# A change to a kernel

A Trainium2 kernel in raw Bass for eight cores. Each change is traced through the code before it is run; then its result is given, and at the end why.

## The inputs

The reference program's inputs, by name, type and shape, before any split over the cores:

~~~text
L0_attn_a_x: float32 [8, 2048, 1024]
L0_attn_a_W_in: float32 [1024, 4096]
L0_attn_a_conv_w: float32 [2048, 1, 4]
L0_attn_a_W_x: float32 [2048, 32]
L0_attn_a_W_dt: float32 [16, 2048]
L0_attn_a_b_dt: float32 [2048]
L0_attn_a_W_Bp: float32 [16, 2048]
L0_attn_a_D_param: float32 [2048]
L0_attn_a_W_out: float32 [2048, 1024]
L0_attn_b_W: float32 [2048, 1024]
L0_ffn_w_gate: int32 [3072, 1024]
L0_ffn_w_up: int32 [3072, 1024]
L0_ffn_w_down: int32 [1024, 3072]
~~~

## The kernel

This version passes the check below. Parts that the changes do not touch are left out, as marked.

~~~python
import math
import numpy as np
import ml_dtypes
import concourse.bass as bass
import concourse.mybir as mybir
from concourse.bass_utils import run_bass_kernel_spmd
F32 = mybir.dt.float32
BF16 = mybir.dt.bfloat16
I32 = mybir.dt.int32
AF = mybir.ActivationFunctionType
ALU = mybir.AluOpType
AX = mybir.AxisListType
P = 128
D = 1024
ND = 8
DI = 2048
NCI = 16
L = 2048
NT = 16
H = 3072
NH = 24
TCM = 512
NKM = L // TCM
NPAIR = NKM * 8
TCF = 512
NKF = L // TCF
EPS = 1e-5
BASE = 16512
TH_MIN = 1.0 - 2.0 * math.exp(-1e-4)
TH_MAX = 1.0 - 2.0 / math.e
def blocks(view, off, step, n, inner):
    return bass.AP(view.tensor, view.offset + off,
                   [list(view.ap[0]), [step, n], [1, inner]])
def build_nc():
    nc = bass.Bass("TRN2", target_bir_lowering=False)
    x_ext = nc.dram_tensor("x", [L, D], F32, kind="ExternalInput")
    w_in = nc.dram_tensor("w_in", [16 * P, 2048], F32, kind="ExternalInput")
    conv_wt = nc.dram_tensor("conv_wt", [P, 64], F32, kind="ExternalInput")
    w_x = nc.dram_tensor("w_x", [P, NCI * 48], F32, kind="ExternalInput")
    w_dt = nc.dram_tensor("w_dt", [17, DI], F32, kind="ExternalInput")
    w_bp = nc.dram_tensor("w_bp", [16, DI], F32, kind="ExternalInput")
    d_par = nc.dram_tensor("d_par", [P, 16], F32, kind="ExternalInput")
    w_out = nc.dram_tensor("w_out", [P, NCI * D], F32, kind="ExternalInput")
    wt_at = nc.dram_tensor("wt_at", [D, 2048], F32, kind="ExternalInput")
    wgu_i = nc.dram_tensor("wgu_i", [H, 2048], I32, kind="ExternalInput")
    wd_i = nc.dram_tensor("wd_i", [H, D], I32, kind="ExternalInput")
    ident_e = nc.dram_tensor("ident", [P, P], BF16, kind="ExternalInput")
    mask_e = nc.dram_tensor("mask", [P, P], F32, kind="ExternalInput")
    out_ext = nc.dram_tensor("out", [L, D], F32, kind="ExternalOutput")
    xs1 = nc.dram_tensor("xs1", [L, D], F32)
    xs2 = nc.dram_tensor("xs2", [L, D], F32)
    xs3 = nc.dram_tensor("xs3", [L, D], F32)
    wgu_c = nc.dram_tensor("wgu_c", [H, 2048], BF16)
    wd_c = nc.dram_tensor("wd_c", [H, D], BF16)
    def sb(name, off, cols, dt, rows=P):
        return nc.alloc_sbuf_tensor_at(name, [rows, cols], dt, offset=off)
    ident = sb("ident_s", BASE, 128, BF16)
    mask = sb("mask_s", BASE + 256, 128, F32)
    convw = sb("convw", BASE + 768, 64, F32)
    dpar = sb("dpar", BASE + 1024, 16, F32)
    carry = sb("carry", BASE + 1088, 16, F32)
    eps = sb("eps", BASE + 1152, 4, F32)
    ehalf = sb("ehalf", BASE + 1184, 4, F32)
    halo = sb("halo", BASE + 1216, 64, BF16)
    whl = sb("whl", BASE + 1344, 128, BF16)
    bns = sb("bns", BASE + 1632, 24, F32)
    fmv = sb("fmv", BASE + 1728, 8, F32)
    fsd = sb("fsd", BASE + 1760, 8, F32)
    frstd = sb("frstd", BASE + 1792, 8, F32)
    fnmr = sb("fnmr", BASE + 1824, 8, F32)
    amv = sb("amv", BASE + 1856, 32, F32)
    asd = sb("asd", BASE + 1984, 16, F32)
    arstd = sb("arstd", BASE + 2048, 16, F32)
    anmr = sb("anmr", BASE + 2112, 16, F32)
    aonepr = sb("aonepr", BASE + 2176, 16, F32)
    m4 = sb("m4", BASE + 2240, 8, F32)
    nmax = sb("nmax", BASE + 2272, 16, F32)
    rsum = sb("rsum", BASE + 2336, 16, F32)
    recip = sb("recip", BASE + 2400, 16, F32)
    F0 = BASE + 2560
    win = sb("win", F0, 32768, BF16)
    wout = sb("wout", F0 + 65536, 16384, BF16)
    xnt = [sb(f"xnt{i}", F0 + 98304 + i * 8192, 4096, BF16) for i in range(2)]
    u = sb("u", F0 + 114688, 8192, BF16)
    yb = sb("yb", F0 + 131072, 8192, BF16)
    th = [sb(f"th{i}", F0 + 147456 + i * 4096, 1024, F32) for i in range(2)]
    ub = [sb(f"ub{i}", F0 + 155648 + i * 4096, 1024, F32) for i in range(2)]
    diag = [sb(f"diag{i}", F0 + 163840 + i * 4096, 2048, BF16) for i in range(2)]
    xcr = [sb(f"xcr{i}", F0 + 172032 + i * 2080, 1040, BF16) for i in range(2)]
    sz = [sb(f"sz{i}", F0 + 176192 + i * 2048, 1024, BF16) for i in range(2)]
    xnb = [sb(f"xnb{i}", F0 + 180288 + i * 2048, 1024, BF16) for i in range(2)]
    wx = sb("wx", F0 + 184384, NCI * 48, BF16)
    xp = sb("xp", F0 + 185920, 512, BF16, rows=48)
    wdb = sb("wdb", F0 + 186944, 2048, BF16, rows=48)
    xt = [sb(f"xt{i}", F0 + 191040 + i * 4096, 1024, F32) for i in range(4)]
    win_stage = [sb(f"win_stage{i}", F0 + o, 2048, F32)
                 for i, o in enumerate((131072, 139264, 147456, 155648))]
    wgu = [sb(f"wgu{i}", F0 + i * 4096, 2048, BF16) for i in range(NH)]
    fxnt = xnt
    wd = [sb(f"wd{i}", F0 + 114688 + i * 2048, 1024, BF16) for i in range(NH)]
    hsb = [sb(f"hsb{i}", F0 + (163840 if i < 8 else 168000) + i * 1024, 512, BF16)
           for i in range(NH)]
    gs = [sb(f"gs{i}", F0 + 172032 + i * 2048, 512, F32) for i in range(2)]
    fxn = [sb(f"fxn{i}", F0 + 192576 + i * 2048, 1024, BF16) for i in range(2)]
    xr = [sb(f"xr{i}", F0 + 196672 + i * 4096, 1024, F32) for i in range(3)]
    wt = [sb(f"wt{i}", F0 + i * 16384, 8192, BF16) for i in range(2)]
    axnt = sb("axnt", F0 + 32768, 16384, BF16)
    kt = sb("kt", F0 + 65536, 16384, BF16)
    vt = sb("vt", F0 + 114688, 16384, BF16)
    probs = [sb(f"probs{i}", F0 + 147456 + i * 4096, 2048, BF16) for i in range(2)]
    probt = [sb(f"probt{i}", F0 + 155648 + i * 4096, 2048, BF16) for i in range(2)]
    ar = [sb("ar0", F0 + 106496, 1024, F32), sb("ar1", F0 + 110592, 1024, F32),
          sb("ar2", F0 + 172032, 1024, F32)]
    axn = [sb(f"axn{i}", F0 + 192576 + i * 2048, 1024, BF16) for i in range(2)]
    cr = [sb(f"cr{i}", F0 + o, 1024, F32)
          for i, o in enumerate((163840, 167936, 176192, 180288, 184384, 188480))] + ar
    ps_s = nc.alloc_psum_tensor("ps_s", [P, 4096], F32)
    psb = [ps_s[:, i * 512:(i + 1) * 512] for i in range(8)]
    tb = [psb[i].bitcast(BF16) for i in range(8)]
    def S(name):
        return nc.alloc_semaphore(name)
    d_const, d_mask, d_wx, d_wdb, d_wout = (S("d_const"), S("d_mask"), S("d_wx"), S("d_wdb"),
                                           S("d_wout"))
    d_win = [S(f"d_win{i}") for i in range(4)]
    d_wz = [S(f"d_wz{i}") for i in range(8)]
    d_x = [S(f"d_x{i}") for i in range(4)]
    d_mst = [S(f"d_mst{i}") for i in range(4)]
    d_wgc, d_wdc = S("d_wgc"), S("d_wdc")
    d_wgu = [S(f"d_wgu{i}") for i in range(8)]
    d_wd = [S(f"d_wd{i}") for i in range(8)]
    d_xr = [S(f"d_xr{i}") for i in range(3)]
    d_fst = [S(f"d_fst{i}") for i in range(3)]
    d_ar = [S(f"d_ar{i}") for i in range(3)]
    d_wt = [S(f"d_wt{i}") for i in range(2)]
    d_cr = [S(f"d_cr{i}") for i in range(9)]
    d_ast = [S(f"d_ast{i}") for i in range(9)]
    m_tr, m_xcmm, m_cv, m_zmm = S("m_tr"), S("m_xcmm"), S("m_cv"), S("m_zmm")
    m_xp, m_db, m_wo = S("m_xp"), S("m_db"), S("m_wo")
    m_sd, m_xcev, m_u, m_sz, m_th, m_a = (S("m_sd"), S("m_xcev"), S("m_u"), S("m_sz"),
                                          S("m_th"), S("m_a"))
    m_init, m_wincast, m_mv, m_xn, m_xnt = (S("m_init"), S("m_wincast"), S("m_mv"), S("m_xn"),
                                            S("m_xnt"))
    m_xpe, m_ub, m_clip, m_scan, m_y, m_res = (S("m_xpe"), S("m_ub"), S("m_clip"), S("m_scan"),
                                               S("m_y"), S("m_res"))
    m_diag, m_g = S("m_diag"), S("m_g")
    f_mv, f_sd, f_xn, f_tr, f_xnt = S("f_mv"), S("f_sd"), S("f_xn"), S("f_tr"), S("f_xnt")
    f_umm, f_silu, f_h = S("f_umm"), S("f_silu"), S("f_h")
    f_dn, f_res = S("f_dn"), S("f_res")
    a_mv, a_sd, a_st, a_xn, a_tr, a_xnt = (S("a_mv"), S("a_sd"), S("a_st"), S("a_xn"),
                                           S("a_tr"), S("a_xnt"))
    a_kmm, a_vmm, a_kev, a_vev = S("a_kmm"), S("a_vmm"), S("a_kev"), S("a_vev")
    a_sc, a_nmax, a_exp, a_xpn = S("a_sc"), S("a_nmax"), S("a_exp"), S("a_xpn")
    a_ptr, a_ptev, a_av, a_x3 = S("a_ptr"), S("a_ptev"), S("a_av"), S("a_x3")
    ptg = [sum((q + 8) // 8 for q in range(qi)) for qi in range(NT + 1)]
    def normed_in(f, c):
        return c in ((2, 3), (1, 2, 3))[f]
    LN2 = 8
    def ln_of(f, c, tt):
        return (LN2 + c * 4 if f else (c - 2) * 4) + tt
    ring = []
    for f in range(2):
        for c in range(NKF):
            if normed_in(f, c + 1):
                ring += [(f, "ln", c + 1, tt) for tt in range(4)]
            ring += [(f, "res", c, tt) for tt in range(4)]
    ring_at = {key: r for r, key in enumerate(ring)}
    stores = {}
    n_st = [0, 0, 0]
    for r, key in enumerate(ring):
        if key[1] == "res":
            n_st[r % 3] += 1
            stores[key] = n_st[r % 3]
    def tile_of(f, c, tt):
        return (f * NKF + c) * 4 + tt
    def stored(f, c):
        out = {}
        for cc in range(c + 1):
            for tt in range(4):
                r = ring_at[(f, "res", cc, tt)]
                out[r % 3] = stores[(f, "res", cc, tt)]
        return sorted(out.items())
    X_LN = (1, 2, 3, 5, 7, 9)
    X_RES = (4, 6, 8, 10)
    def sp_program(e):
        def load_gate_up(f, hi):
            n = f * NH + hi
            if n >= 8:
                e.wait_ge(d_wgu[n % 8], 16 * (n // 8))
            e.dma_start(wgu[hi][:], wgu_c[hi * P:(hi + 1) * P, :]).then_inc(d_wgu[n % 8], 16)
        def load_down(f, hi):
            n = f * NH + hi
            if n >= 8:
                e.wait_ge(d_wd[n % 8], 16 * (n // 8))
            e.dma_start(wd[hi][:], wd_c[hi * P:(hi + 1) * P, :]).then_inc(d_wd[n % 8], 16)
        def load_x(f, kind, c, tt):
            r = ring_at[(f, kind, c, tt)]
            if r >= 3:
                pf, pkind, pc, ptt = ring[r - 3]
                if pkind == "ln":
                    e.wait_ge(f_xn, ln_of(pf, pc, ptt) + 1)
                else:
                    e.wait_ge(d_fst[r % 3], 16 * stores[ring[r - 3]])
            t = c * 4 + tt
            src = xs1 if f == 0 else xs3
            e.dma_start(xr[r % 3][:], src[t * P:(t + 1) * P, :]).then_inc(d_xr[r % 3], 16)
        def load_chunk(f, c):
            if normed_in(f, c + 1):
                for tt in range(4):
                    load_x(f, "ln", c + 1, tt)
            for tt in range(4):
                load_x(f, "res", c, tt)
        def load_a(t):
            if t >= 3:
                e.wait_ge(a_xn, t - 2)
            e.dma_start(ar[t % 3][:], xs2[t * P:(t + 1) * P, :]).then_inc(d_ar[t % 3], 16)
        def load_core(q):
            if q >= 9:
                e.wait_ge(d_ast[q % 9], 16 * (q // 9))
            if q in (9, 10, 11, 12):
                e.wait_ge(f_xn, LN2 + q - 9 + 1)
            e.dma_start(cr[q % 9][:], xs2[q * P:(q + 1) * P, :]).then_inc(d_cr[q % 9], 16)
        for tt in range(2, 4):
            e.dma_start(xt[tt][:], x_ext[tt * P:(tt + 1) * P, :]).then_inc(d_x[tt], 16)
        e.dma_start(dpar[:], d_par[:]).then_inc(d_const, 16)
        for g in range(8):
            if g >= 4:
                e.wait_ge(m_wincast, g - 3)
            e.dma_start(win_stage[g % 4][:], w_in[g * P:(g + 1) * P, :]).then_inc(d_win[g % 4], 16)
        e.dma_start(mask[:], mask_e[:]).then_inc(d_mask, 16)
        for k in range(NKM):
            for tt in range(4):
                if k == 0:
                    e.wait_ge(m_xn, 4 + tt + 1)
                else:
                    e.wait_ge(d_mst[tt], 16 * k)
                t = 4 * ((k + 2) % 4) + tt
                src = x_ext if k < 2 else xs1
                e.dma_start(xt[tt][:], src[t * P:(t + 1) * P, :]).then_inc(d_x[tt], 16)
            for tt in range(4):
                e.wait_ge(m_xn, 4 * (k + 2) + tt + 1)
                t = 4 * k + tt
                e.dma_start(xt[tt][:], x_ext[t * P:(t + 1) * P, :]).then_inc(d_x[tt], 16)
            if k == 2:
                e.wait_ge(m_xcmm, NPAIR)
                e.wait_ge(d_wgc, 16 * NH)
                for hi in range(8):
                    load_gate_up(0, hi)
            elif k == 3:
                e.wait_ge(m_zmm, NPAIR)
                for hi in range(8, 16):
                    load_gate_up(0, hi)
            for tt in range(4):
                t = 4 * k + tt
                e.wait_ge(m_res, t + 1)
                e.dma_start(xs1[t * P:(t + 1) * P, :], xt[tt][:]).then_inc(d_mst[tt], 16)
        e.wait_ge(m_wo, NT)
        e.wait_ge(m_res, NT)
        e.wait_ge(m_g, NPAIR)
        for hi in range(16, NH):
            load_gate_up(0, hi)
        e.wait_ge(d_wdc, 16 * NH)
        for hi in range(NH):
            load_down(0, hi)
        for tt in range(4):
            e.wait_ge(d_mst[tt], 16 * NKM)
        for c in range(NKF - 1):
            load_chunk(0, c)
        for tt in range(3):
            load_x(0, "res", 3, tt)
        e.wait_ge(f_h, 4 * NH)
        for slot, n in stored(0, 2):
            e.wait_ge(d_fst[slot], 16 * n)
        for t in range(3):
            load_a(t)
        load_x(0, "res", 3, 3)
        for t in range(3, 12):
            load_a(t)
        for slot, n in stored(0, 3):
            e.wait_ge(d_fst[slot], 16 * n)
        for t in range(12, NT):
            load_a(t)
        for q in range(6):
            load_core(q)
        e.wait_ge(a_xn, NT)
        for q in range(6, 9):
            load_core(q)
        e.wait_ge(a_kmm, 32)
        e.wait_ge(a_vmm, 32)
        for hi in range(8):
            load_gate_up(1, hi)
        for q in range(9, NT):
            load_core(q)
        e.wait_ge(a_sc, NT)
        for hi in range(8, NH):
            load_gate_up(1, hi)
        e.wait_ge(a_av, NT)
        for hi in range(NH):
            load_down(1, hi)
        for s in range(9):
            e.wait_ge(d_ast[s], 16 * (2 if s < 7 else 1))
        for c in range(NKF):
            load_chunk(1, c)
        for slot, n in stored(1, 3):
            e.wait_ge(d_fst[slot], 16 * n)
    def pe_program(e):
        def m_transpose(j, tt):
            n = 4 * j + tt
            e.wait_ge(m_xn, n + 1)
            if n == 0:
                e.wait_ge(d_const, 16 * 3)
            if n >= 2:
                e.wait_ge(m_xnt, n - 1)
            if j >= 2:
                e.wait_ge(m_sz, 8 * (j - 1))
            for dj in range(ND):
                i = e.transpose(tb[4 + tt % 2][:, dj * P:(dj + 1) * P],
                                xnb[tt % 2][:, dj * P:(dj + 1) * P], ident[:])
            i.then_inc(m_tr, 1)
        def in_proj(k, slab, bank):
            for half in range(2):
                for dj in range(ND):
                    col = slab * 2048 + dj * 256 + half * P
                    i = e.matmul(psb[bank + half], win[:, col:col + P],
                                 xnt[k % 2][:, dj * TCM:(dj + 1) * TCM],
                                 start=(dj == 0), stop=(dj == ND - 1))
            return i
        def xc_pair(n):
            k, p = divmod(n, 8)
            if p == 0:
                e.wait_ge(m_xnt, 4 * k + 4)
                if k >= 2:
                    e.wait_ge(m_res, 4 * (k - 2) + 3)
            if k == 0:
                e.wait_ge(m_wincast, p + 1)
            if n >= 1:
                e.wait_ge(m_xcev, n)
            in_proj(k, p, 0).then_inc(m_xcmm, 1)
        def z_pair(n):
            k, p = divmod(n, 8)
            if k == 0:
                e.wait_ge(d_wz[p], 16)
            if n >= 1:
                e.wait_ge(m_sz, n)
            else:
                e.wait_ge(m_xnt, 8)
            in_proj(k, 8 + p, 4).then_inc(m_zmm, 1)
        def conv(n):
            k, p = divmod(n, 8)
            e.wait_ge(m_diag, n + 1)
            e.wait_ge(m_xcev, n + 1)
            if n >= 1:
                e.wait_ge(m_u, n)
            if p == 0 and k >= 2:
                e.wait_ge(m_res, 4 * (k - 2) + 4)
            for half in range(2):
                for hl in range(2):
                    for j in range(4):
                        col = ((half * 2 + hl) * 4 + j) * P
                        i = e.matmul(psb[2 + half], diag[n % 2][:, col:col + P],
                                     xcr[n % 2][:, half * 520 + 1 + j:half * 520 + 1 + j + TCM],
                                     start=(hl == 0 and j == 0), stop=(hl == 1 and j == 3))
            i.then_inc(m_cv, 1)
        def x_proj(k):
            e.wait_ge(m_u, 8 * k + 8)
            if k == 0:
                e.wait_ge(d_wx, 16)
            else:
                e.wait_ge(m_th, 16 * k)
            for ci in range(NCI):
                i = e.matmul(psb[6][0:48, :], wx[:, ci * 48:(ci + 1) * 48],
                             u[:, ci * TCM:(ci + 1) * TCM],
                             start=(ci == 0), stop=(ci == NCI - 1))
            i.then_inc(m_xp, 1)
        def dt_b(n, half):
            k, p = divmod(n, 8)
            ci = 2 * p + half
            if ci == 0:
                e.wait_ge(m_xpe, k + 1)
                if k == 0:
                    e.wait_ge(d_wdb, 32)
            if 2 * n + half:
                e.wait_ge(m_th, 2 * n + half)
                e.wait_ge(m_ub, 2 * n + half)
            e.matmul(psb[6], wdb[0:17, ci * P:(ci + 1) * P], xp[0:17, :], start=True, stop=True)
            e.matmul(psb[7], wdb[32:48, ci * P:(ci + 1) * P], xp[32:48, :],
                     start=True, stop=True).then_inc(m_db, 1)
        def out_proj(k, tt, c0, c1):
            t = 4 * k + tt
            if c0 == 0:
                if t == 0:
                    e.wait_ge(d_wout, 16 * 4)
                if tt < 2 and k == NKM - 1:
                    e.wait_ge(f_h, 7 + tt)
                elif tt == 0:
                    e.wait_ge(m_xcev, 8 * k + 16)
                elif tt == 1:
                    e.wait_ge(m_u, 8 * k + 16)
                if tt >= 2:
                    e.wait_ge(m_res, t - 1)
                elif t >= 4:
                    e.wait_ge(m_res, t - 2)
            for ci in range(c0, c1):
                if tt == 0 and ci % 2 == 0:
                    e.wait_ge(m_g, 8 * k + ci // 2 + 1)
                for half in range(2):
                    i = e.matmul(psb[2 * (tt % 2) + half],
                                 yb[:, ci * TCM + tt * P:ci * TCM + (tt + 1) * P],
                                 wout[:, ci * D + half * 512:ci * D + (half + 1) * 512],
                                 start=(ci == 0), stop=(ci == NCI - 1))
            if c1 == NCI:
                i.then_inc(m_wo, 1)
        def gate_up(f, c, hi):
            q = (f * NKF + c) * NH + hi
            if c == 0:
                n = f * NH + hi
                e.wait_ge(d_wgu[n % 8], 16 * (n // 8 + 1))
            if f == 0 and c == 0:
                if hi == 0:
                    e.wait_ge(m_xnt, 20)
                if hi in (0, 1):
                    e.wait_ge(m_res, 11 + hi)
                elif hi in (8, 9):
                    e.wait_ge(m_res, 15 + hi - 8)
            if q >= 2:
                e.wait_ge(f_h, q - 1)
            for gu in range(2):
                for dj in range(ND):
                    col = gu * 1024 + dj * P
                    i = e.matmul(psb[2 * (hi % 2) + gu], wgu[hi][:, col:col + P],
                                 fxnt[c % 2][:, dj * 512:(dj + 1) * 512],
                                 start=(dj == 0), stop=(dj == ND - 1))
            i.then_inc(f_umm, 1)
        for tt in range(4):
            m_transpose(0, tt)
        for p in range(8):
            xc_pair(p)
            if p >= 1:
                conv(p - 1)
            if p == 6:
                m_transpose(1, 0)
                m_transpose(1, 1)
        m_transpose(1, 2)
        m_transpose(1, 3)
        conv(7)
        z_pair(0)
        x_proj(0)
        for k in range(NKM):
            for p in range(8):
                n = 8 * k + p
                dt_b(n, 0)
                if n == 0:
                    xc_pair(8)
                else:
                    z_pair(n)
                dt_b(n, 1)
                if k + 1 < NKM:
                    if n:
                        xc_pair(n + 8)
                    if p >= 1:
                        conv(n + 7)
                else:
                    gate_up(0, 0, p)
            if k + 1 < NKM:
                conv(8 * k + 15)
            m_transpose(k + 2, 0)
            m_transpose(k + 2, 1)
            out_proj(k, 0, 0, 14)
# ... lines 468 to 474 left out
        def f_transpose(f, c, gi):
            for tt in (2 * gi, 2 * gi + 1):
                n = ln_of(f, c, tt)
                e.wait_ge(f_xn, n + 1)
                for dj in range(ND):
                    i = e.transpose(tb[4 + tt][:, dj * P:(dj + 1) * P],
                                    fxn[tt % 2][:, dj * P:(dj + 1) * P], ident[:])
                i.then_inc(f_tr, 1)
        def a_transpose(g):
            for t in (2 * g, 2 * g + 1):
                e.wait_ge(a_xn, t + 1)
                if t >= 2:
                    e.wait_ge(a_xnt, t - 1)
                else:
                    e.wait_ge(f_h, 4 * NH)
                for dj in range(ND):
                    i = e.transpose(tb[t % 2][:, dj * P:(dj + 1) * P],
                                    axn[t % 2][:, dj * P:(dj + 1) * P], ident[:])
                i.then_inc(a_tr, 1)
        def ffn(f):
            for c in range(NKF):
# ... lines 496 to 508 left out
                elif f == 0 and c == 0:
                    e.wait_ge(m_xnt, 24)
                    e.wait_ge(m_th, 2 * NPAIR)
                    e.wait_ge(m_ub, 2 * NPAIR)
                for tt in range(4):
                    t = tile_of(f, c, tt)
# ... lines 515 to 532 left out
        def kv_bank(b):
            if b >= 6:
                cc, j = divmod(b - 6, 16)
                if j < 8:
                    e.wait_ge(a_kev, cc * 8 + j + 1)
                else:
                    e.wait_ge(a_vev, cc * 8 + j - 8 + 1)
            elif b == 2:
                e.wait_ge(f_res, 16)
            return psb[2 + b % 6]
        def keys(c):
            e.wait_ge(a_xnt, 4 * c + 4)
            if c == 0:
                e.wait_ge(d_wt[0], 16 * 8)
            for jc in range(ND):
                bank = kv_bank(16 * c + jc)
                for dj in range(ND):
                    i = e.matmul(bank, wt[0][:, dj * 1024 + jc * P:dj * 1024 + (jc + 1) * P],
                                 axnt[:, dj * 2048 + c * 512:dj * 2048 + (c + 1) * 512],
                                 start=(dj == 0), stop=(dj == ND - 1))
                i.then_inc(a_kmm, 1)
        def values(c):
            if c == 0:
                e.wait_ge(d_wt[1], 16 * 8)
            for j in range(8):
                tt, half = 4 * c + j // 2, j % 2
                bank = kv_bank(16 * c + 8 + j)
                for dj in range(ND):
                    i = e.matmul(bank, axnt[:, dj * 2048 + tt * P:dj * 2048 + (tt + 1) * P],
                                 wt[1][:, dj * 1024 + half * 512:dj * 1024 + (half + 1) * 512],
                                 start=(dj == 0), stop=(dj == ND - 1))
                i.then_inc(a_vmm, 1)
# ... lines 565 to 636 left out
    def act_program(e):
        def m_sqrt(j):
            e.wait_ge(m_mv, 2 * j + 2)
            e.activation(fsd[:, 0:4], blocks(fmv[:], 1, 2, 4, 1), AF.Sqrt, bias=eps[:, 0:1]
                         ).then_inc(m_sd, 2)
        def xc_out(n):
            e.wait_ge(m_xcmm, n + 1)
            if n >= 2:
                e.wait_ge(m_cv, n - 1)
                e.wait_ge(m_diag, n)
            e.copy(blocks(xcr[n % 2][:], 4, 520, 2, TCM), ps_s[:, 0:1024]).then_inc(m_xcev, 1)
        def u_out(n):
            k, p = divmod(n, 8)
            e.wait_ge(m_cv, n + 1)
            if k >= 1:
                e.wait_ge(m_y, n - 7)
                if p == 0:
                    e.wait_ge(m_xp, k)
            e.activation(u[:, 2 * p * TCM:2 * (p + 1) * TCM], ps_s[:, 1024:2048], AF.Silu
                         ).then_inc(m_u, 1)
        def th_out(n, half):
            e.wait_ge(m_db, 2 * n + half + 1)
            if n == 0 and half == 0:
                e.wait_ge(m_wincast, 8)
            if n >= 2 and half == 0:
                e.wait_ge(m_g, n - 1)
            e.activation(th[n % 2][:, half * TCM:(half + 1) * TCM], psb[6], AF.Tanh, scale=0.5
                         ).then_inc(m_th, 1)
        def z_out(n):
            e.wait_ge(m_zmm, n + 1)
            if n >= 2:
                e.wait_ge(m_g, n - 1)
            e.activation(sz[n % 2][:], ps_s[:, 2048:3072], AF.Silu).then_inc(m_sz, 1)
        def decay(n):
            e.wait_ge(m_clip, n + 1)
            e.activation(th[n % 2][:], th[n % 2][:], AF.Ln, scale=-math.e / 2, bias=ehalf[:, 0:1]
                         ).then_inc(m_a, 1)
        def gate_out(f, c, hi):
            q = (f * NKF + c) * NH + hi
            e.wait_ge(f_umm, q + 1)
            if q >= 2:
                e.wait_ge(f_h, q - 1)
            e.activation(gs[hi % 2][:], psb[2 * (hi % 2)], AF.Silu, scale=1.0 / 127.0
                         ).then_inc(f_silu, 1)
        for tt in range(2):
            e.dma_start(xt[tt][:], x_ext[tt * P:(tt + 1) * P, :]).then_inc(d_x[tt], 16)
        e.dma_start(ident[:], ident_e[:]).then_inc(d_const, 16)
        e.dma_start(convw[:], conv_wt[:]).then_inc(d_const, 16)
        e.wait_ge(m_init, 1)
        for g in range(2):
            e.wait_ge(m_mv, g + 1)
            e.activation(fsd[:, 2 * g:2 * g + 2], blocks(fmv[:], 4 * g + 1, 2, 2, 1), AF.Sqrt,
                         bias=eps[:, 0:1]).then_inc(m_sd, 1)
        for tt in range(4):
            e.wait_ge(m_tr, tt + 1)
            e.copy(blocks(xnt[0][:], tt * P, TCM, ND, P), tb[4 + tt % 2]).then_inc(m_xnt, 1)
        for tt in range(4):
            e.wait_ge(m_xn, tt + 1)
            e.dma_start(xt[tt][:], x_ext[(4 + tt) * P:(5 + tt) * P, :]).then_inc(d_x[tt], 16)
        for p in range(8):
            xc_out(p)
# ... lines 698 to 701 left out
        u_out(7)
        for n in range(NPAIR):
            k, p = divmod(n, 8)
            if k + 1 < NKM and p >= 2:
# ... lines 706 to 719 left out
        def f_sqrt(f, c, gi):
            e.wait_ge(f_mv, ln_of(f, c, 0) // 2 + gi + 1)
            e.activation(fsd[:, 2 * gi:2 * gi + 2], blocks(fmv[:], 4 * gi + 1, 2, 2, 1), AF.Sqrt,
                         bias=eps[:, 0:1]).then_inc(f_sd, 1)
        def a_sqrt(g):
            e.wait_ge(a_mv, g + 1)
            e.activation(asd[:, 2 * g:2 * g + 2], blocks(amv[:], 4 * g + 1, 2, 2, 1), AF.Sqrt,
                         bias=eps[:, 0:1]).then_inc(a_sd, 1)
        def store(f, c, tt):
            r = ring_at[(f, "res", c, tt)]
            t = c * 4 + tt
            e.wait_ge(f_res, tile_of(f, c, tt) + 1)
            dst = xs2 if f == 0 else out_ext
            e.dma_start(dst[t * P:(t + 1) * P, :], xr[r % 3][:]).then_inc(d_fst[r % 3], 16)
        def ffn(f):
            for c in range(NKF):
                for hi in range(8 if f == 0 and c == 0 else 0, NH):
                    if f == 1 and c == 0 and hi == 0:
                        e.wait_ge(d_ast[8], 16)
                    gate_out(f, c, hi)
                    if normed_in(f, c + 1) and hi in (3, 11):
                        f_sqrt(f, c + 1, hi // 8)
                for tt in range(4):
                    if f == 0 and c == 3:
                        a_sqrt(tt)
                    store(f, c, tt)
        def attention():
# ... lines 747 to 757 left out
            for it in range(NT + 2):
# ... lines 759 to 768 left out
                if it == 6:
                    e.wait_ge(f_mv, LN2 // 2 + 2)
                    e.activation(fsd[:, 0:4], blocks(fmv[:], 1, 2, 4, 1), AF.Sqrt, bias=eps[:, 0:1]
                                 ).then_inc(f_sd, 2)
                if 1 <= it <= NT:
# ... lines 774 to 784 left out
    def dve_program(e):
        def mean_var(tiles, outs):
            for j in range(2):
                for half in range(2):
                    e.bn_stats(bns[:, j * 12 + half * 6:j * 12 + half * 6 + 6],
                               tiles[j][:, half * 512:(half + 1) * 512])
            e.drain()
            for j in range(2):
                i = e.bn_aggr(outs[j], bns[:, j * 12:j * 12 + 12])
            return i
        def m_stats(j, g):
            for tt in (2 * g, 2 * g + 1):
                e.wait_ge(d_x[tt], 16 * X_LN[j])
            mean_var(xt[2 * g:2 * g + 2], [fmv[:, 2 * tt:2 * tt + 2] for tt in (2 * g, 2 * g + 1)]
                     ).then_inc(m_mv, 1)
        def m_rstd(j, g, n):
            e.wait_ge(m_sd, 2 * j + g + n // 2)
            inv_sd(fmv, fsd, frstd, fnmr, 2 * g, n)
            e.drain()
        def m_norm(j, tt):
            n = 4 * j + tt
            if n >= 2:
                e.wait_ge(m_tr, n - 1)
            e.tensor_scalar(xnb[tt % 2][:], xt[tt][:], frstd[:, tt:tt + 1], fnmr[:, tt:tt + 1],
                            op0=ALU.mult, op1=ALU.add).then_inc(m_xn, 1)
        def m_evac(j, tt):
            e.wait_ge(m_tr, 4 * j + tt + 1)
            e.tensor_copy(blocks(xnt[j % 2][:], tt * P, TCM, ND, P), tb[4 + tt % 2]
                          ).then_inc(m_xnt, 1)
        def w_cast(g):
            e.wait_ge(d_win[g % 4], 16 * (g // 4 + 1))
            e.tensor_copy(win[:, g * 2048:(g + 1) * 2048], win_stage[g % 4][:]
                          ).then_inc(m_wincast, 1)
        def xp_out(k):
            e.wait_ge(m_xp, k + 1)
            e.tensor_copy(xp[0:16, :], psb[6][0:16, :])
            e.tensor_copy(xp[32:48, :], psb[6][32:48, :]).then_inc(m_xpe, 1)
        def ub_out(n, half):
            k, p = divmod(n, 8)
            ci = 2 * p + half
            e.wait_ge(m_db, 2 * n + half + 1)
            if half == 0:
                e.wait_ge(m_u, n + 1)
                if n >= 2:
                    e.wait_ge(m_g, n - 1)
            e.tensor_mul(ub[n % 2][:, half * TCM:(half + 1) * TCM],
                         u[:, ci * TCM:(ci + 1) * TCM], psb[7]).then_inc(m_ub, 1)
        def clip(n):
            e.wait_ge(m_th, 2 * n + 2)
            e.tensor_scalar(th[n % 2][:], th[n % 2][:], TH_MIN, TH_MAX, op0=ALU.max, op1=ALU.min
                            ).then_inc(m_clip, 1)
# ... lines 836 to 855 left out
        def m_residual(k, tt):
            t = 4 * k + tt
            e.wait_ge(d_x[tt], 16 * X_RES[k])
            e.wait_ge(m_wo, t + 1)
            for half in range(2):
                part = xt[tt][:, half * 512:(half + 1) * 512]
                i = e.tensor_add(part, part, psb[2 * (tt % 2) + half])
            i.then_inc(m_res, 1)
        def hidden(f, c, hi):
            e.wait_ge(f_silu, (f * NKF + c) * NH + hi + 1)
            e.tensor_mul(hsb[hi][:], gs[hi % 2][:], psb[2 * (hi % 2) + 1]).then_inc(f_h, 1)
        def f_stats(f, c, gi):
            rs = [ring_at[(f, "ln", c, 2 * gi + j)] for j in range(2)]
            for r in rs:
                e.wait_ge(d_xr[r % 3], 16 * (r // 3 + 1))
            mean_var([xr[r % 3] for r in rs],
                     [fmv[:, 2 * tt:2 * tt + 2] for tt in (2 * gi, 2 * gi + 1)]).then_inc(f_mv, 1)
        def inv_sd(mv, sdt, rs, nm, c0, n):
            e.reciprocal(rs[:, c0:c0 + n], sdt[:, c0:c0 + n])
            e.drain()
            return e.scalar_tensor_tensor(nm[:, c0:c0 + n], blocks(mv[:], 2 * c0, 2, n, 1), -1.0,
                                          rs[:, c0:c0 + n], op0=ALU.mult, op1=ALU.mult)
        def f_norm(f, c, gi):
            e.wait_ge(f_sd, ln_of(f, c, 0) // 2 + gi + 1)
            inv_sd(fmv, fsd, frstd, fnmr, 2 * gi, 2)
            e.drain()
            for j in range(2):
                tt = 2 * gi + j
                t = ln_of(f, c, tt)
                r = ring_at[(f, "ln", c, tt)]
                if t >= 2:
                    e.wait_ge(f_tr, t - 1)
                e.tensor_scalar(fxn[j][:], xr[r % 3][:], frstd[:, tt:tt + 1], fnmr[:, tt:tt + 1],
                                op0=ALU.mult, op1=ALU.add).then_inc(f_xn, 1)
        def f_evac(f, c, gi):
            for j in range(2):
                tt = 2 * gi + j
                e.wait_ge(f_tr, ln_of(f, c, tt) + 1)
                e.tensor_copy(blocks(fxnt[c % 2][:], tt * P, 512, ND, P), tb[4 + tt]
                              ).then_inc(f_xnt, 1)
        def a_stats(g):
            ts = (2 * g, 2 * g + 1)
            for t in ts:
                e.wait_ge(d_ar[t % 3], 16 * (t // 3 + 1))
            mean_var([ar[t % 3] for t in ts], [amv[:, 2 * t:2 * t + 2] for t in ts]
                     ).then_inc(a_mv, 1)
        def a_norm(g):
            e.wait_ge(a_sd, g + 1)
            inv_sd(amv, asd, arstd, anmr, 2 * g, 2)
            e.tensor_scalar_add(aonepr[:, 2 * g:2 * g + 2], arstd[:, 2 * g:2 * g + 2], 1.0)
            e.drain()
            for t in (2 * g, 2 * g + 1):
                if t >= 2:
                    e.wait_ge(a_tr, t - 1)
                else:
                    e.wait_ge(f_tr, LN2)
                e.tensor_scalar(axn[t % 2][:], ar[t % 3][:], arstd[:, t:t + 1], anmr[:, t:t + 1],
                                op0=ALU.mult, op1=ALU.add).then_inc(a_xn, 1)
        def a_evac(g):
            for t in (2 * g, 2 * g + 1):
                e.wait_ge(a_tr, t + 1)
                if t == 0:
                    e.wait_ge(f_umm, 4 * NH)
                e.tensor_copy(blocks(axnt[:], t * P, 2048, ND, P), tb[t % 2]).then_inc(a_xnt, 1)
        def residual(f, c, tt):
            t = tile_of(f, c, tt)
            r = ring_at[(f, "res", c, tt)]
            e.wait_ge(d_xr[r % 3], 16 * (r // 3 + 1))
            e.wait_ge(f_dn, t + 1)
            for half in range(2):
                i = e.scalar_tensor_tensor(xr[r % 3][:, half * 512:(half + 1) * 512],
                                           psb[4 + 2 * (tt % 2) + half], 1.0 / (127.0 * 127.0),
                                           xr[r % 3][:, half * 512:(half + 1) * 512],
                                           op0=ALU.mult, op1=ALU.add)
            i.then_inc(f_res, 1)
# ... lines 931 to 969 left out
        def attention():
            def keys_out(c, j):
                b = 16 * c + j
                e.wait_ge(a_kmm, 8 * c + j + 1)
                e.tensor_copy(kt[:, j * 2048 + c * 512:j * 2048 + (c + 1) * 512], psb[2 + b % 6]
                              ).then_inc(a_kev, 1)
# ... lines 976 to 988 left out
            for it in range(NT + 2):
                if it < NT:
# ... lines 991 to 995 left out
                    if q == 0:
                        e.wait_ge(d_mask, 16)
                    diag = ps_s[:, sbase + q * P:sbase + (q + 1) * P]
                    e.tensor_add(diag, diag, mask[:])
                    e.drain()
                    e.reduce_max(nmax[:, q:q + 1], ps_s[:, sbase:sbase + width], axis=AX.X,
# ... lines 1002 to 1008 left out
                            e.wait_ge(a_av, q - 1)
                        e.tensor_copy(probt[q % 2][:, g * 1024:g * 1024 + cnt * P],
                                      tb[6 + g][:, 0:cnt * P]).then_inc(a_ptev, 1)
                    e.reciprocal(recip[:, q:q + 1], rsum[:, q:q + 1])
                if it >= 2:
                    q = it - 2
                    e.wait_ge(a_av, q + 1)
                    e.wait_ge(a_xpn, q + 1)
                    e.drain()
                    for half in range(2):
                        t = cr[q % 9][:, half * 512:(half + 1) * 512]
                        i = e.scalar_tensor_tensor(t, psb[4 + half], recip[:, q:q + 1], t,
                                                   op0=ALU.mult, op1=ALU.add)
                    i.then_inc(a_x3, 1)
                if it == 5:
                    for tt in (0, 2):
                        e.drain()
                        mean_var(cr[tt:tt + 2], [fmv[:, 2 * j:2 * j + 2] for j in (tt, tt + 1)]
                                 ).then_inc(f_mv, 1)
                if it == 6:
                    e.wait_ge(f_sd, LN2 // 2 + 2)
                    inv_sd(fmv, fsd, frstd, fnmr, 0, 4)
                    e.drain()
                if 6 <= it <= 9:
                    tt = it - 6
                    if tt >= 2:
                        e.wait_ge(f_tr, LN2 + tt - 1)
                    else:
                        e.wait_ge(a_tr, 16)
                    e.tensor_scalar(fxn[tt % 2][:], cr[tt][:], frstd[:, tt:tt + 1],
                                    fnmr[:, tt:tt + 1], op0=ALU.mult, op1=ALU.add).then_inc(f_xn, 1)
                if 7 <= it <= 10:
                    tt = it - 7
                    e.wait_ge(f_tr, LN2 + tt + 1)
                    e.tensor_copy(blocks(fxnt[0][:], tt * P, 512, ND, P), tb[7]).then_inc(f_xnt, 1)
        e.memset(eps[:], EPS)
        e.memset(ehalf[:], math.e / 2)
        e.memset(carry[:], 0.0)
        e.memset(halo[:], 0.0)
        e.memset(xp[0:32, :], 1.0).then_inc(m_init, 1)
        m_stats(0, 0)
        e.drain()
        m_stats(0, 1)
        m_rstd(0, 0, 2)
        m_norm(0, 0)
        m_norm(0, 1)
        m_rstd(0, 1, 2)
        m_norm(0, 2)
        m_norm(0, 3)
        e.wait_ge(d_const, 16 * 3)
        for hl in range(2):
            dst = blocks(whl[:], 4 * hl, 8, NCI, 4)
            if hl == 0:
                e.tensor_copy(dst, blocks(convw[:], 0, 4, NCI, 4))
                e.drain()
            else:
                e.tensor_sub(dst, blocks(convw[:], 0, 4, NCI, 4), blocks(whl[:], 0, 8, NCI, 4)
                             ).then_inc(m_init, 1)
        for g in range(5):
            w_cast(g)
        m_stats(1, 0)
        e.drain()
        m_stats(1, 1)
        w_cast(5)
        m_rstd(1, 0, 4)
        m_norm(1, 0)
        m_norm(1, 1)
        w_cast(6)
        w_cast(7)
        m_evac(1, 0)
        m_norm(1, 2)
        m_evac(1, 1)
        m_norm(1, 3)
        m_evac(1, 2)
        m_evac(1, 3)
        xp_out(0)
        for k in range(NKM):
            for p in range(8):
                n = 8 * k + p
                ub_out(n, 0)
                ub_out(n, 1)
                clip(n)
                if p == 2:
                    m_stats(k + 2, 0)
                    e.drain()
                    m_stats(k + 2, 1)
                elif p == 4:
                    m_rstd(k + 2, 0, 4)
                    m_norm(k + 2, 0)
                    m_norm(k + 2, 1)
                scan(n)
                if k + 1 == NKM:
                    hidden(0, 0, p)
            m_evac(k + 2, 0)
            m_norm(k + 2, 2)
            m_evac(k + 2, 1)
            m_norm(k + 2, 3)
            if k + 1 < NKM:
                xp_out(k + 1)
            m_evac(k + 2, 2)
            m_evac(k + 2, 3)
            for tt in range(4):
                m_residual(k, tt)
        ffn(0)
        attention()
        ffn(1)
    def pool_program(e):
        def keep(n):
            p = n % 8
            e.wait_ge(m_xcev, n + 1)
            e.wait_ge(m_diag, n + 1)
            e.tensor_copy(blocks(halo[:], 8 * p + 1, 4, 2, 3),
                          blocks(xcr[n % 2][:], 513, 520, 2, 3))
        def taps(n):
            p = n % 8
            if n >= 2:
                e.wait_ge(m_cv, n - 1)
            e.tensor_copy(blocks(xcr[n % 2][:], 1, 520, 2, 3), blocks(halo[:], 8 * p + 1, 4, 2, 3))
            row = list(ident[:].ap[0])
            one = bass.AP(ident[:].tensor, ident[:].offset, [row, [0, 16], [1, P]])
            w = whl[:, 16 * p:16 * (p + 1)]
            each = bass.AP(w.tensor, w.offset, [list(w.ap[0]), [1, 16], [0, P]])
            e.tensor_mul(blocks(diag[n % 2][:], 0, P, 16, P), one, each).then_inc(m_diag, 1)
        def gated(n):
            k, p = divmod(n, 8)
            e.wait_ge(m_scan, n + 1)
            e.tensor_copy(carry[:, 2 * p:2 * p + 2], blocks(ub[n % 2][:], TCM - 1, TCM, 2, 1))
            e.wait_ge(m_y, n + 1)
            e.wait_ge(m_sz, n + 1)
            if n == 0:
                e.wait_ge(m_wincast, 8)
            if p == 0 and k >= 1:
                e.wait_ge(m_wo, 4 * k)
            e.tensor_mul(yb[:, 2 * p * TCM:2 * (p + 1) * TCM], th[n % 2][:], sz[n % 2][:]
                         ).then_inc(m_g, 1)
        e.dma_start(wx[:], w_x[:]).then_inc(d_wx, 16)
        e.dma_start(wdb[0:17, :], w_dt[:]).then_inc(d_wdb, 16)
        e.dma_start(wdb[32:48, :], w_bp[:]).then_inc(d_wdb, 16)
        e.wait_ge(m_init, 2)
        for p in range(8):
            if p >= 1:
                keep(p - 1)
            taps(p)
            if p in (3, 5):
                for g in range(4 * (p // 2 - 1), 4 * (p // 2)):
                    e.dma_start(win[:, (8 + g) * 2048:(9 + g) * 2048],
                                w_in[(8 + g) * P:(9 + g) * P, :]).then_inc(d_wz[g], 16)
        for g in range(4):
            e.dma_start(wout[:, g * 4096:(g + 1) * 4096], w_out[:, g * 4096:(g + 1) * 4096]
                        ).then_inc(d_wout, 16)
        for n in range(NPAIR):
            if n + 7 < NPAIR - 8:
                keep(n + 7)
            if n + 8 < NPAIR:
                taps(n + 8)
            for hi in range(2 * n, min(2 * n + 2, 2 * NH)):
                if hi < NH:
                    e.dma_start(wgu_c[hi * P:(hi + 1) * P, :], wgu_i[hi * P:(hi + 1) * P, :]
                                ).then_inc(d_wgc, 16)
                else:
                    lo = (hi - NH) * P
                    e.dma_start(wd_c[lo:lo + P, :], wd_i[lo:lo + P, :]).then_inc(d_wdc, 16)
            gated(n)
        e.wait_ge(f_umm, 4 * NH)
        for halfw in range(2):
            for dj in range(ND):
                e.dma_start(wt[halfw][:, dj * 1024:(dj + 1) * 1024],
                            wt_at[dj * P:(dj + 1) * P, halfw * 1024:(halfw + 1) * 1024]
                            ).then_inc(d_wt[halfw], 16)
    block = nc.Block()
    with block as b:
        b.sync(sp_program)
        b.tensor(pe_program)
        b.vector(dve_program)
        b.scalar(act_program)
        b.gpsimd(pool_program)
    return nc
_NC_CACHE = None
def kernel(L0_attn_a_x, L0_attn_a_W_in, L0_attn_a_conv_w, L0_attn_a_W_x,
           L0_attn_a_W_dt, L0_attn_a_b_dt, L0_attn_a_W_Bp, L0_attn_a_D_param,
           L0_attn_a_W_out, L0_attn_b_W, L0_ffn_w_gate, L0_ffn_w_up,
           L0_ffn_w_down):
    global _NC_CACHE
    x = np.ascontiguousarray(np.asarray(L0_attn_a_x, dtype=np.float32))
    w_in = np.ascontiguousarray(
        np.asarray(L0_attn_a_W_in, np.float32).reshape(ND, P, 2, 8, 256)
        .transpose(2, 3, 1, 0, 4).reshape(16 * P, 2048))
    conv_w = np.asarray(L0_attn_a_conv_w, np.float32).reshape(DI, 4)
    conv_wt = np.ascontiguousarray(
        conv_w.reshape(NCI, P, 4).transpose(1, 0, 2).reshape(P, NCI * 4))
    w_x = np.zeros((DI, 48), np.float32)
    w_x[:, 0:16] = np.asarray(L0_attn_a_W_x, np.float32)[:, 0:16]
    w_x[:, 32:48] = np.asarray(L0_attn_a_W_x, np.float32)[:, 16:32]
    w_x_pad = np.ascontiguousarray(
        w_x.reshape(NCI, P, 48).transpose(1, 0, 2).reshape(P, NCI * 48))
    w_dt = np.ascontiguousarray(np.concatenate(
        [np.asarray(L0_attn_a_W_dt, np.float32),
         np.asarray(L0_attn_a_b_dt, np.float32).reshape(1, DI)], axis=0))
    w_bp = np.ascontiguousarray(np.asarray(L0_attn_a_W_Bp, np.float32))
    d_par = np.ascontiguousarray(
        np.asarray(L0_attn_a_D_param, np.float32).reshape(NCI, P).T)
    w_out = np.ascontiguousarray(
        np.asarray(L0_attn_a_W_out, np.float32).reshape(NCI, P, D).transpose(1, 0, 2)
        .reshape(P, NCI * D))
    wt_at = np.ascontiguousarray(np.asarray(L0_attn_b_W, np.float32).T)
    wgu_i = np.ascontiguousarray(np.concatenate(
        [np.asarray(w, np.int32).reshape(NH, P, ND, P).transpose(0, 3, 2, 1).reshape(NH, P, 1024)
         for w in (L0_ffn_w_gate, L0_ffn_w_up)], axis=2).reshape(H, 2048))
    wd_i = np.ascontiguousarray(np.asarray(L0_ffn_w_down, np.int32).T)
    ident = np.eye(P).astype(ml_dtypes.bfloat16)
    mask = np.where(np.tril(np.ones((P, P), bool)), 0.0,
                    -1e30).astype(np.float32)
    if _NC_CACHE is None:
        _NC_CACHE = build_nc()
    nc = _NC_CACHE
    common = {
        "w_in": w_in, "conv_wt": conv_wt, "w_x": w_x_pad, "w_dt": w_dt,
        "w_bp": w_bp, "d_par": d_par, "w_out": w_out,
        "wt_at": wt_at, "wgu_i": wgu_i, "wd_i": wd_i,
        "ident": ident, "mask": mask,
    }
    in_maps = [dict(common, x=np.ascontiguousarray(x[c])) for c in range(8)]
    res = run_bass_kernel_spmd(nc, in_maps, core_ids=list(range(8)))
    return np.stack([r["out"] for r in res.results]).astype(np.float32)
~~~

## The check

Each version is built for the chip and then run in the instruction-level simulator with its race detector on. The run must end, and the outputs must be finite and agree with the reference within bounds. A version can fail by a data race, a semaphore race, a deadlock, NaN or inf, wrong values, a read of memory that it has not written, or a refusal by the build. The simulator fills memory that was never written with NaN and refuses most reads of bytes that still belong to an earlier tile. The race detector takes semaphore waits and drains, with what follows from them, as order. Queue order serves between TensorE's matmuls and transposes, except in the row-tile case below; on another engine it does not order a compute instruction's write after an earlier compute instruction's read, whatever the distance. It also counts as data races, when nothing orders them, two engines on one PSUM bank and 32-partition quadrant, reads included; two matmuls from different row tiles of one tiling mode into one bank and quadrant; and two Pool instructions in which different Q7 cores both read or both write the same 16 partitions, the cores being counted from each operand's start partition. A wait on an engine's compute instruction covers its earlier compute instructions. Most reads of SBUF or PSUM bytes last written under another tensor's name are refused, padding included.

## Change 1, to the kernel above

~~~diff
--- before.py
+++ after.py
@@ -50,6 +50,7 @@
     xs1 = nc.dram_tensor("xs1", [L, D], F32)
     xs2 = nc.dram_tensor("xs2", [L, D], F32)
     xs3 = nc.dram_tensor("xs3", [L, D], F32)
+    dg_c = nc.dram_tensor("dg_c", [8 * P, 2048], BF16)
     wgu_c = nc.dram_tensor("wgu_c", [H, 2048], BF16)
     wd_c = nc.dram_tensor("wd_c", [H, D], BF16)
     def sb(name, off, cols, dt, rows=P):
@@ -121,6 +122,7 @@
         return nc.alloc_semaphore(name)
     d_const, d_mask, d_wx, d_wdb, d_wout = (S("d_const"), S("d_mask"), S("d_wx"), S("d_wdb"),
                                            S("d_wout"))
+    d_dgst, d_dg = S("d_dgst"), [S("d_dg0"), S("d_dg1")]
     d_win = [S(f"d_win{i}") for i in range(4)]
     d_wz = [S(f"d_wz{i}") for i in range(8)]
     d_x = [S(f"d_x{i}") for i in range(4)]
@@ -227,7 +229,16 @@
                 e.wait_ge(m_wincast, g - 3)
             e.dma_start(win_stage[g % 4][:], w_in[g * P:(g + 1) * P, :]).then_inc(d_win[g % 4], 16)
         e.dma_start(mask[:], mask_e[:]).then_inc(d_mask, 16)
+        def load_diag(n):
+            if n < NPAIR:
+                if n == 8:
+                    e.wait_ge(d_dgst, 16 * 8)
+                e.wait_ge(m_cv, n - 1)
+                p = n % 8
+                e.dma_start(diag[n % 2][:], dg_c[p * P:(p + 1) * P, :]).then_inc(d_dg[n % 2], 16)
         for k in range(NKM):
+            load_diag(8 * k + 8)
+            load_diag(8 * k + 9)
             for tt in range(4):
                 if k == 0:
                     e.wait_ge(m_xn, 4 + tt + 1)
@@ -236,7 +247,15 @@
                 t = 4 * ((k + 2) % 4) + tt
                 src = x_ext if k < 2 else xs1
                 e.dma_start(xt[tt][:], src[t * P:(t + 1) * P, :]).then_inc(d_x[tt], 16)
-            for tt in range(4):
+            for p in range(2, 6):
+                load_diag(8 * k + 8 + p)
+            for tt in range(2):
+                e.wait_ge(m_xn, 4 * (k + 2) + tt + 1)
+                t = 4 * k + tt
+                e.dma_start(xt[tt][:], x_ext[t * P:(t + 1) * P, :]).then_inc(d_x[tt], 16)
+            load_diag(8 * k + 14)
+            load_diag(8 * k + 15)
+            for tt in range(2, 4):
                 e.wait_ge(m_xn, 4 * (k + 2) + tt + 1)
                 t = 4 * k + tt
                 e.dma_start(xt[tt][:], x_ext[t * P:(t + 1) * P, :]).then_inc(d_x[tt], 16)
@@ -347,6 +366,8 @@
         def conv(n):
             k, p = divmod(n, 8)
             e.wait_ge(m_diag, n + 1)
+            if n >= 8:
+                e.wait_ge(d_dg[n % 2], 16 * ((n - 8) // 2 + 1))
             e.wait_ge(m_xcev, n + 1)
             if n >= 1:
                 e.wait_ge(m_u, n)
@@ -1123,12 +1144,20 @@
             p = n % 8
             if n >= 2:
                 e.wait_ge(m_cv, n - 1)
-            e.tensor_copy(blocks(xcr[n % 2][:], 1, 520, 2, 3), blocks(halo[:], 8 * p + 1, 4, 2, 3))
+            i = e.tensor_copy(blocks(xcr[n % 2][:], 1, 520, 2, 3),
+                              blocks(halo[:], 8 * p + 1, 4, 2, 3))
+            if n >= 8:
+                i.then_inc(m_diag, 1)
+                return
+            if n >= 2:
+                e.wait_ge(d_dgst, 16 * (n - 1))
             row = list(ident[:].ap[0])
             one = bass.AP(ident[:].tensor, ident[:].offset, [row, [0, 16], [1, P]])
             w = whl[:, 16 * p:16 * (p + 1)]
             each = bass.AP(w.tensor, w.offset, [list(w.ap[0]), [1, 16], [0, P]])
             e.tensor_mul(blocks(diag[n % 2][:], 0, P, 16, P), one, each).then_inc(m_diag, 1)
+            e.wait_ge(m_diag, n + 1)
+            e.dma_start(dg_c[p * P:(p + 1) * P, :], diag[n % 2][:]).then_inc(d_dgst, 16)
         def gated(n):
             k, p = divmod(n, 8)
             e.wait_ge(m_scan, n + 1)
~~~

### Trace

1. The diff, in order.
 - A DRAM tensor `dg_c`, [1024, 2048] BF16.
 - Semaphores `d_dgst` (one), `d_dg[0]` and `d_dg[1]`.
 - SP: `load_diag(n)` for n = 8..31 writes `diag[n % 2]` from `dg_c`. Two calls come at the head of each k, four after the first x loads, and two between the residual x loads for tt 1 and tt 2.
 - PE: `conv(n)` waits additionally on `d_dg[n % 2]` for n >= 8.
 - Pool: `taps(n)` for n >= 8 now only copies the halo and increments `m_diag`. For n < 8 it still builds the diagonal, then waits on `m_diag` and stores to `dg_c` with `d_dgst` += 16. For n >= 2 it waits on `d_dgst` before building.

2. Shapes and legality. `diag[i]` is [128, 2048] BF16, 4096 bytes per partition. `dg_c[p * P:(p + 1) * P, :]` is [128, 2048] BF16, and p = 0..7 covers 1024 rows exactly. Neither direction casts, so the SP load is legal as HWDGE and the Pool store as SWDGE. No SBUF is added. Each of the eight `dg_c` row blocks is written once before `load_diag(8)` passes `e.wait_ge(d_dgst, 16 * 8)`. That wait asks for every increment the semaphore ever gets, so it cannot be met early, and later loads sit behind it on SP.

3. Does `m_diag` still count properly? For n < 8 the multiply increments it; for n >= 8 the copy does. There is one increment per n, all on Pool in order. ACT's `xc_out(n)` waits `m_diag >= n`, meaning taps(n-1), which stands after keep(n-2) on Pool. In the loop, `keep(n + 7)` precedes `taps(n + 8)`, so the relation survives. PE's `conv(n)` waits n+1, which covers the halo columns 1..3 and 521..523 of `xcr[n % 2]`.

4. Is the halo still ordered on Pool? `keep(n)` writes the slots that `taps(n)` read; its `m_diag >= n + 1` wait covers that read. taps(n+8) reads what keep(n) wrote. For n = 10, keep(11) waits `m_diag >= 12`, covering taps(11) and therefore keep(10). For the last, taps(31) waits `m_cv >= 30`; conv(29) waited `m_diag >= 30`, which covers taps(29) and keep(23). Closed.

5. The loads: `load_diag(n)` waits `m_cv >= n - 1`, so conv(n-2), the last reader of that buffer, is done. For n = 8 that is conv(6). Stores 6 and 7, which also read the diag buffers, are covered by the 128 count. On `d_dg`, n = 8 gives `d_dg[0]` 16, n = 10 gives 32, n = 30 gives 16*12 = 192. conv(10) asks 16*(2//2+1) = 32 and conv(31) asks 16*(23//2+1) = 192. Load n is issued only after conv(n-2), which had waited for load n-2, so each `d_dg` semaphore has one load in flight and its waits are unambiguous.

6. Can SP's new position cause a cycle? At k = 0, load_diag(9) needs conv(7), which needs m_transpose(1, 3), hence x loads issued by ACT; nothing still ahead on SP is needed. The four x loads then go out, feeding m_stats(2) at DVE p = 2. Loads 10..13 need conv(8)..conv(11), at PE p = 1..4. The two residual loads need m_xn 9 and 10, from DVE p = 4. Loads 14 and 15 need conv(12) and conv(13), at PE p = 5 and 6, neither of which needs a residual x tile. At k = 1, loads 16 and 17 need conv(14) and conv(15), both before out_proj(0). At k = 2 the last is 31, needing conv(29); at k = 3 the calls find n >= 32 and do nothing. No cycle shows in the printed lines.

7. Later tenants: `hsb[0..7]` occupy the diag bytes. hidden(0, 0, 0) waits on `f_silu`, which follows gate_up(0, 0, 0), behind conv(31) on PE; conv(31) waited for its load. Closed.

8. Now the Pool stores. Each is
 `e.dma_start(dg_c[...], diag[n % 2][:]).then_inc(d_dgst, 16)`
 after `e.wait_ge(m_diag, n + 1)`, so the multiply is complete before the read. Reuse of the buffer is guarded by `e.wait_ge(d_dgst, 16 * (n - 1))`. Question: does that count name store n-2?
 - taps(0): no `d_dgst` wait; store 0 issued from `diag[0]`.
 - keep(0): waits `m_xcev` 1 and `m_diag` 1; neither concerns a store.
 - taps(1): n < 2, so no `m_cv` and no `d_dgst` wait; store 1 issued from `diag[1]`.
 - taps(2): `m_cv >= 1`, then `d_dgst >= 16`. Both stores may be in flight, with 32 increments pending on one semaphore.

9. Can store 1's increments contribute to 16? The Trainium skill's page on DMA says a Pool-issued DMA posts +1 from each of 16 engines that finish independently, and that with two DMAs in flight on one semaphore a wait for the first can pass before it has landed. Pool queue order does not help, since nothing orders DMAs across engines. The printed lines contain no wait on store 0 before store 1 is issued: PE's conv(0) reads `diag[0]` but says nothing of the store.

10. A middle trip and the last: taps(4) asks 48 with stores 0..3 issued (64 possible), and store 3 can fill in for store 2. taps(7) asks 96 with stores 0..6 issued (112 possible). At every n from 2 to 7 one more store than the count names is outstanding. By contrast `d_wdb`, `d_wout`, `d_wgc` and `d_wt` are awaited only at their full totals. The consequence is that taps(2)'s multiply may overwrite `diag[0]` while store 0 still reads it.

11. Weighing. The `d_dg` side, halo, counts and SP order close. The unfixed place is `d_dgst`: first met at taps(2), where the wait for 16 can be met by store 0 or store 1. This is structural on every schedule for a detector of such waits. The overwrite of `diag[0]` under store 0 is its consequence, and could be reported as a data race instead; the ambiguous wait comes first in the program. The forecast is a semaphore race.

Verdict before the run: it fails with a semaphore race (chance of passing: 8 in 100).

### Result

The version failed with a semaphore race.

~~~text
SemaphoreRace: Pool (I-14066) waits for semaphore $105 d_dgst >= 16, which can be met by Pool (I-14053) (incremented it to 16) and also by Pool (I-14060) (incremented it to 32): on hardware the wait may pass after either.
~~~

## Trying a fix

Steps 8 to 11 found it. I-14066 is the wait of `taps(2)` for `d_dgst >= 16`; I-14053 and I-14060 are stores 0 and 1. Each diagonal buffer needs its own store semaphore, awaited before its next store, with both totals awaited on SP.

~~~diff
--- before.py
+++ after.py
@@ -123,5 +123,5 @@
     d_const, d_mask, d_wx, d_wdb, d_wout = (S("d_const"), S("d_mask"), S("d_wx"), S("d_wdb"),
                                            S("d_wout"))
-    d_dgst, d_dg = S("d_dgst"), [S("d_dg0"), S("d_dg1")]
+    d_dgst, d_dg = [S("d_dgst0"), S("d_dgst1")], [S("d_dg0"), S("d_dg1")]
     d_win = [S(f"d_win{i}") for i in range(4)]
     d_wz = [S(f"d_wz{i}") for i in range(8)]
@@ -233,5 +233,6 @@
             if n < NPAIR:
                 if n == 8:
-                    e.wait_ge(d_dgst, 16 * 8)
+                    for s in d_dgst:
+                        e.wait_ge(s, 16 * 4)
                 e.wait_ge(m_cv, n - 1)
                 p = n % 8
@@ -1151,5 +1152,5 @@
                 return
             if n >= 2:
-                e.wait_ge(d_dgst, 16 * (n - 1))
+                e.wait_ge(d_dgst[n % 2], 16 * (n // 2))
             row = list(ident[:].ap[0])
             one = bass.AP(ident[:].tensor, ident[:].offset, [row, [0, 16], [1, P]])
@@ -1158,5 +1159,5 @@
             e.tensor_mul(blocks(diag[n % 2][:], 0, P, 16, P), one, each).then_inc(m_diag, 1)
             e.wait_ge(m_diag, n + 1)
-            e.dma_start(dg_c[p * P:(p + 1) * P, :], diag[n % 2][:]).then_inc(d_dgst, 16)
+            e.dma_start(dg_c[p * P:(p + 1) * P, :], diag[n % 2][:]).then_inc(d_dgst[n % 2], 16)
         def gated(n):
             k, p = divmod(n, 8)
~~~

`taps(n)` asks 16 * (n // 2) on its parity, exactly the stores issued there, and store n follows that wait. SP asks 64 on each, the four stores' total, before any load. Every wait then has one reading. One more semaphore is used and no space. SP's order is unchanged; the remaining risk is a fault hidden behind the first, in the new load positions or in left-out lines, and it looks small. Chance of passing: 90 in 100.

The patched version passed the check.

The pass confirms that with one store semaphore per buffer the waits on `d_dgst[0]` and `d_dgst[1]` are accepted, and that the run ends with values within bounds in the simulator; the patched version was not run on a chip. The patch cures the fault. It gives up nothing of the change: a store on one buffer may still overlap a store on the other. The printed code shows no other place to mend.

## Why change 1 failed

The deciding rule is on the Trainium skill's DMA page: two DMAs in flight must not share a semaphore whose partial count is awaited, because their engines finish independently. Before the change no DMA read these buffers. Their only reader was `conv`, and `m_cv >= n - 1` in `taps(n)` covered it.

Results on a chip can be wrong: the multiply may overwrite `diag[0]` while store 0 reads it, leaving mixed rows in `dg_c`. How often that would happen was not measured.

The trace in hindsight. The forecast before the first run was right. Steps 8 to 10 decided it, and they hold.

Recounted: 192 for load 30 (16 × 12), 96 asked at n = 7 with 112 possible, and 192 for conv(31) agree with the code. The pass of the patched version bears out, for the simulator, the no-cycle reading of step 6, which rested on printed lines only, and the halo, `d_dg` and later-tenant checks of steps 4, 5 and 7. The overwrite in steps 10 and 11 was not reported separately.

To carry over. When several DMAs use one semaphore, look at each wait on it. An increment that the wait does not count is safe if it is ordered after the wait or after the increments that the wait counts. Where neither holds, ask for every increment issued so far, or give each buffer its own semaphore with one DMA in flight on it.
